# A change to a kernel

A Trainium2 kernel in raw Bass. Each change is traced through the code before it is run; then its result is given, and at the end why.

## The inputs

The reference program's inputs, by name, type and shape:

~~~text
x: float32 [2, 2048, 512]
cond_2048: float32 [2, 1024]
mask_BxSx1_fk1: float32 [2, 2048, 1]
L0_cond_ln_w: float32 [512]
L0_cond_ln_b: float32 [512]
L0_cond_Wq: float32 [512, 512]
L0_cond_bq: float32 [512]
L0_cond_Wk: float32 [512, 512]
L0_cond_bk: float32 [512]
L0_cond_Wv: float32 [512, 512]
L0_cond_bv: float32 [512]
L0_cond_W_emb: float32 [1024, 1024]
L0_cond_b_emb: float32 [1024]
L0_cond_ln2_w: float32 [512]
L0_cond_ln2_b: float32 [512]
L0_cond_W_out: float32 [512, 512]
L0_cond_b_out: float32 [512]
~~~

## The kernel

This version passes the check below. Parts that the changes do not touch are left out, as marked.

~~~python
from contextlib import ExitStack
import concourse.bass as bass
from concourse import mybir
F32 = mybir.dt.float32
F32R = mybir.dt.float32r
U32 = mybir.dt.uint32
I32 = mybir.dt.int32
ALU = mybir.AluOpType
ACT = mybir.ActivationFunctionType
AX_X = mybir.AxisListType.X
P = 128
EPS = 1e-5
MASK_PENALTY = 1e6
RSQRT_SEED = 0x5F3759DF
def cond_linear_attention(nc, x, cond, mask, ln_w, ln_b, wq, bq, wk, bk, wv, bv, w_emb, b_emb,
                          ln2_w, ln2_b, w_out, b_out, out):
    B, S, D = x.shape
    TE = cond.shape[1]
    DH = 64
    NB = D // P
    NT = 4
    T = S // P
# ... lines 23 to 25 left out
    YS = 2 * P
# ... lines 27 to 35 left out
    LNW, LNB, LN2W, LN2B, BEMB = 0, NB, 2 * NB, 3 * NB, 4 * NB
    COND = BEMB + 2 * NB
    MASK = COND + B * NTE
    ROWS = MASK + B * T
# ... lines 40 to 42 left out
    HT = 12
# ... lines 44 to 47 left out
    with ExitStack() as ctx:
# ... lines 49 to 52 left out
        ps = ctx.enter_context(nc.psum_tensor("ps", [P, 8, 512], F32))
        KB, QB, TB, OB, ZB, YB, YTB = 0, 1, 2, 3, 4, 5, 7
# ... lines 55 to 57 left out
        wv_mod = sb("wv_mod", [P, NB, D])
        bk_all, bq_all, bo_all = (sb(n, [P, D]) for n in ("bk_all", "bq_all", "bo_all"))
        ident = sb("ident", [P, P])
        part = sb("part", [P, P])
        x_in = sb("x_in", [P, XR, D])
        zT_hi, zT_lo = sb("zT_hi", [P, 2, NB, P], F32R), sb("zT_lo", [P, 2, NB, P], F32R)
        kf = sb("kf", [P, T, D])
# ... lines 65 to 76 left out
        cols = sb("cols", [P, ROWS])
        lnb_w = sb("lnb_w", [P, NB])
# ... lines 79 to 85 left out
        def stat_tiles(n):
            return {"raw": sb(n + "_raw", [P, NT, 6]), "mv": sb(n + "_mv", [P, NT, 2]),
# ... lines 88 to 91 left out
        def in_psum(st, bank, at):
            mv = ps[:, bank, at:at + 2 * NT].rearrange("p (t k) -> p t k", k=2)
            v, bits, a, b = (ps[:, bank, at + 2 * NT + NT * k:at + 3 * NT + NT * k] for k in range(4))
            return {"raw": st["raw"], "mv": mv, "v": v, "bits": bits.bitcast(U32), "y": st["y"], "a": a, "b": b}
        yst_ps = [in_psum(yst[k], QB, 64 * k) for k in range(2)]
        xst_ps = [in_psum(xst, bank, 128) for bank in (QB, YB)]
# ... lines 98 to 104 left out
        def h_hi(m):
            if m < HT:
                return (zm_hi, ek_hi)[m % 2][:, HI - 1, :]
            return zT_hi[:, m % 4].rearrange("p f c -> p (f c)") if m % 4 < 2 else wk_hi[:, m % 4 - 2, :]
        def h_lo(m):
            if m < HT:
                return (zm_lo, ek_lo)[m % 2][:, LO - 1, :]
            return zT_lo[:, m % 4].rearrange("p f c -> p (f c)") if m % 4 < 2 else wk_lo[:, m % 4 - 2, :]
        def y_of(m):
            return y[:, m % YR, :] if m < T else kf[:, m - T, :]
        def y_bank(m):
            return QB if T <= m < T + YF and m % 2 else YB
        def yt_bank(m):
            return ps[:, KB if m >= T and m % 2 == 0 else YTB, :]
        def u_of(m):
            if m >= T:
                return yt_bank(m)
            return u[:] if m < HT or m % 2 == 0 else y[:, 4, :]
        def th_of(m):
            if m >= T:
                return (th, u)[m % 2][:]
            return th[:] if m < HT or m % 2 == 0 else y[:, 5, :]
        def o_bank(m):
            return ps[:, OB if m < HT or m % 2 else ZB, :]
        def res_of(m):
            return res[:, m % RR, :] if m < 2 * T - XR else x_in[:, m - 2 * T + XR, :]
        def z_bank(m):
            return ps[:, YTB if m == 1 else ZB, :]
        def masked_by_act(n):
            return n >= 3 and n % 2 == 1
        def flat(t):
# ... lines 136 to 142 stand in the diff
        ln_rows = eq[0:FIRST, 15, 0:P]
# ... lines 144 to 150 stand in the diff
            k_ps k_sum k_max q_ps q_sum q_max q_shift q_exp kmT_ps kcol_ok kmax_ps
            k_shift k_exp ek_hi_ok ek_lo_ok zm_ok zm_hi_ok zm_lo_ok g_ps g_done gT_a gT_d den_sum den_ok
            att_ps den_ps rz_ok att_step
            eqT_ps eqT_ok eqT1_ps eqT1_ok y_ps y_rec y_ok ystat y_norm y_mom y_step yn_ok yn_late ynT_ps u_ok th_ok h_ok h_hi_ok h_lo_ok
            o_ps o_ok res_b""".split()
        s = {n: sem(n) for n in names}
        x_pair = [sem(f"x_pair{j}") for j in range(XR // 2)]
        x_first = sem("x_first")
        res_in = [sem(f"res_in{t}") for t in range(RR)]
        res_late = [sem(f"res_late{t}") for t in range(XR // 2)]
        stored = [sem(f"stored{t}") for t in range(RR)]
        def blk(t, n):
            return t[:, n * P:(n + 1) * P]
        def nth_masked(b, n, by_act):
            mine = [k for k in range(T) if masked_by_act(k) == by_act]
            return b * len(mine) + mine.index(n) + 1
        def x_use(b, state, n):
# ... lines 168 to 173 left out
        def _(sp):
# ... lines 175 to 189 left out
            def spread(v, to, done):
                sp.dma_start(to, v.rearrange("(o d) -> o d", o=1).broadcast_to([P, D])).then_inc(s[done], 16)
# ... lines 192 to 194 left out
            sp.dma_start(wq_raw, wq.rearrange("(c p) n -> p c n", p=P)).then_inc(s["wq_in"], 16)
# ... lines 196 to 204 left out
            spread(bq, bq_all[:], "bq_in")
# ... lines 206 to 208 left out
            sp.dma_start(wv_mod[:], wv.rearrange("(c p) n -> p c n", p=P)).then_inc(s["wv_in"], 16)
            spread(bv, bv_all, "bias_in")
# ... lines 211 to 255 left out
        def _(act):
            def copy(o, i, done, scale=1.0):
                act.activation(o, i, ACT.Copy, scale=scale).then_inc(s[done], 1)
            def ln_weight(f):
                return cols[:, LNW + f:LNW + f + 1]
            for v, at in ((ln_w, LNW), (ln_b, LNB)):
# ... lines 262 to 270 left out
            def zT_high(b, n):
# ... lines 272 to 275 left out
                copy(flat(zT_hi[:, n % 2]), z_bank(m), "zT_hi_ok")
            def exp_q(b, n):
                act.wait_ge(s["q_shift"], T * b + n + 1)
                if b:
                    act.wait_ge(s["eqT_ps"], n + 1)
                elif n < NB:
                    act.wait_ge(s["wq_lo_ok"], n + 1)
                act.activation(eq[:, n, :], qs[:, n % 2, :], ACT.Exp).then_inc(s["q_exp"], 1)
            def exp_k(b, n):
                act.wait_ge(s["k_shift"], T * b + n + 1)
                act.activation(kf[:, n, :], kf[:, n, :], ACT.Exp).then_inc(s["k_exp"], 1)
# ... lines 287 to 291 left out
            def ek_high(b, n):
                act.wait_ge(s["k_exp"], T * b + n + 1)
                place_free(b, n)
                copy(ek_hi[:, n % HI, :], kf[:, n, :], "ek_hi_ok")
            def zm_high(b, n):
# ... lines 297 to 306 left out
                copy(zm_hi[:, n % HI, :], x_in[:, at, :], "zm_hi_ok")
            def state_steps(b, last=lambda n: None):
# ... lines 309 to 314 left out
                for j in (0, 2):
                    act.wait_ge(s["g_done"], (NB - 1) * b + j + 1)
                    copy(gT[:, j, :], ps[:, j, :], "gT_a")
            def sums_out(b):
                act.wait_ge(s["den_sum"], b + 1)
                copy(den[:], ps[:, YB, :], "den_ok")
            def turned_q(n):
# ... lines 322 to 324 left out
                copy(flat(eqT[:, n % 2]), ps[:, TB, :], "eqT_ok")
            def turned_q_in_place(n):
                act.wait_ge(s["eqT1_ps"], n + 1)
                copy(eq[:, n, :], ps[:, TB if n < T - 1 else KB, :], "eqT1_ok")
# ... lines 329 to 332 left out
            def scale_shift(m):
                act.wait_ge(s["ynT_ps"], m + 1)
                if m >= T:
                    act.wait_ge(s["h_lo_ok"], m - 1)
                    for f in range(NB):
                        act.activation(blk(th_of(m), f), blk(yt_bank(m), f), ACT.Silu, bias=ab[:, 1, 1, f:f + 1],
# ... lines 339 to 348 left out
                if m:
                    act.wait_ge(s["h_lo_ok"], m if m <= HT else m - 1)
                act.activation(th_of(m), u_of(m), ACT.Tanh).then_inc(s["th_ok"], 1)
            def h_high(m):
# ... lines 353 to 362 left out
                copy(h_hi(m), th_of(m), "h_hi_ok")
            act.wait_ge(s["part_ok"], 1)
            act.activation(rz[:], part[:, 0:NB], ACT.Tanh).then_inc(s["table_ok"], 1)
            act.wait_ge(s["cols_ok"], 1)
            def wk_high(f):
                copy(wk_hi[:, f, :], wk_raw[:, f, :], "wk_hi_ok", ln_weight(f))
            def wq_high(f):
                copy(wq_hi[:, f, :], wq_raw[:, f, :], "wq_hi_ok", ln_weight(f))
            act.wait_ge(s["wk_in0"], 16)
            wk_high(0)
            wk_high(1)
            normalise_x(0, 0)
            normalise_x(0, 1)
            zT_high(0, 0)
            act.wait_ge(s["wk_in1"], 16)
            wk_high(2)
            wk_high(3)
            zT_high(0, 1)
            act.wait_ge(s["wq_in"], 16)
# ... lines 382 to 389 stand in the diff
                if 2 <= n + 1 < T:
                    zT_high(0, n + 1)
                if 4 <= n + 2 < T:
                    normalise_x(0, n + 2)
                if n:
                    if n - 1 < T - 2:
                        exp_q(0, n - 1)
                if n == 2:
                    act.wait_ge(s["cols_ok"], 2)
                    act.activation(semb_t[:], cols[:, COND:MASK], ACT.Tanh, scale=0.5).then_inc(s["sig_ok"], 1)
                if 2 <= n < 2 + NB:
                    if n == 2:
                        act.wait_ge(s["wo_in"], 16)
                    copy(wo_hi[:, n - 2, :], wo_raw[:, n - 2, :], "wo_hi_ok")
# ... lines 404 to 422 stand in the diff
            zT_high(1, 0)
            sums_out(0)
            normalise_x(1, 1)
            turned_q(0)
            for t in range(T):
                if t + 1 < T:
                    zT_high(1, t + 1)
                if t + 1 < T:
                    turned_q(t + 1)
                if t >= NT:
                    normalise_y(t - NT)
                if t >= 5:
                    h_high(t - 5)
                if t:
                    exp_q(1, t - 1)
                if t < NT:
                    normalise_x(1, t + 2)
# ... lines 440 to 443 left out
                if NT <= t < T - 2:
                    normalise_x(1, t + 2)
                if t >= NT:
                    scale_shift(t - NT)
            h_high(HT - 1)
            zm_high(1, 0)
            normalise_y(HT + 1)
            exp_k(1, 0)
            ek_high(1, 0)
            zm_high(1, 1)
            exp_k(1, 1)
            ek_high(1, 1)
            scale_shift(HT)
            exp_q(1, T - 1)
            def last_outputs(n):
                if n == 1:
# ... lines 460 to 466 stand in the diff
                    normalise_y(HT + 3)
                if n == 9:
                    scale_shift(HT + 2)
                if n == 11:
                    h_high(HT + 2)
            state_steps(1, last_outputs)
            sums_out(1)
            turned_q_in_place(T - 2)
            turned_q_in_place(T - 1)
            scale_shift(HT + 3)
            h_high(HT + 3)
            normalise_y(T)
            normalise_y(T + 1)
            scale_shift(T)
            scale_shift(T + 1)
            h_high(T)
# ... lines 483 to 490 left out
        def _(pool):
# ... lines 492 to 495 left out
            for f in range(NB):
                pool.wait_ge(s["wq_scaled"], f + 1)
                pool.tensor_tensor(wq_lo[:, f, :], wq_scaled[:, f, :], wq_hi[:, f, :].bitcast(F32),
                                   ALU.subtract).then_inc(s["wq_lo_ok"], 1)
            def q_shift(b, n):
                pool.wait_ge(s["q_max"], T * b + n + 1)
                q_heads = qs[:, n % 2, :].rearrange("p (h d) -> p h d", h=H)
                pool.tensor_tensor(q_heads, q_heads, qmax[:, n % 2, :].unsqueeze(2).broadcast_to([P, H, DH]),
                                   ALU.subtract).then_inc(s["q_shift"], 1)
            def h_low(m):
                pool.wait_ge(s["h_hi_ok"], m + 1)
                if 2 <= m < HT:
                    pool.wait_ge(s["o_ps"], m - 1)
                elif m >= T:
                    pool.wait_ge(s["o_ps"], m - 3)
                pool.tensor_tensor(h_lo(m), th_of(m), h_hi(m).bitcast(F32), ALU.subtract).then_inc(s["h_lo_ok"], 1)
            def add_bias(m):
# ... lines 513 to 516 left out
                pool.tensor_tensor(res_of(m), res_of(m), bo_all[:], ALU.add).then_inc(s["res_b"], 1)
            steps_done = [0]
            def y_root(m):
# ... lines 520 to 523 left out
                st, of, tiles = yst[c % 2], slice(0, end - first), slice(first, end)
# ... lines 525 to 529 left out
                root, r = st["y"][:, of].bitcast(F32), y_r[:, tiles]
                for k in range(3):
                    step(pool.tensor_tensor(st["b"][:, of], st["v"][:, of], root, ALU.mult))
                    step(pool.tensor_tensor(st["a"][:, of], st["b"][:, of], root, ALU.mult))
                    step(pool.tensor_scalar(st["b"][:, of], st["a"][:, of], -0.5, 1.5, ALU.mult, ALU.add))
                    step(pool.tensor_tensor(r, st["b"][:, of], root, ALU.mult))
                    root = r
                step(pool.tensor_tensor(st["a"][:, of], st["mv"][:, of, 0], r, ALU.mult))
                pool.tensor_scalar(y_shift[:, tiles], st["a"][:, of], -1.0, None, ALU.mult).then_inc(s["y_norm"], 1)
            for n in range(T):
                q_shift(0, n)
                if 2 <= n < 2 + NB:
                    f = n - 2
                    pool.wait_ge(s["wo_hi_ok"], f + 1)
                    pool.tensor_tensor(wo_lo[:, f, :], wo_raw[:, f, :], wo_hi[:, f, :].bitcast(F32),
                                       ALU.subtract).then_inc(s["wo_lo_ok"], 1)
            pool.wait_ge(s["bias_in"], 32)
            for t in range(T):
                if t >= 5:
                    h_low(t - 5)
                    add_bias(t - 5)
                if t == T - 1:
# ... lines 552 to 559 stand in the diff
            y_root(T + 1)
            h_low(T - 1)
            y_root(T + 3)
            for m in range(T, 2 * T):
                h_low(m)
                if m == T + 1:
                    y_root(T + 5)
                add_bias(m - 1)
            add_bias(2 * T - 1)
        @block.vector
        def _(dve):
            def carry():
                dve.memset(go[:], 0.0)
            steps_of = {"xstat": 0, "ystat": 0}
            def tile_stats(src, st, t, step):
                steps_of[step] += 1
                dve.bn_stats(st["raw"][:, t, :], src).then_inc(s[step], 1)
            def finish_part(k, st, tiles, r, shift, step, done):
                def link(ins):
                    steps_of[step] += 1
                    ins.then_inc(s[step], 1)
                def here():
                    dve.wait_ge(s[step], steps_of[step])
                of = slice(0, tiles)
                here()
                if k == 0:
                    carry()
                    for t in range(tiles):
                        link(dve.bn_aggr(st["mv"][:, t, :], st["raw"][:, t, :]))
                    here()
                    link(dve.tensor_scalar(st["v"][:, of], st["mv"][:, of, 1], EPS, None, ALU.add))
                    here()
                    link(dve.tensor_scalar(st["bits"][:, of], st["v"][:, of].bitcast(U32), 1, None, ALU.logical_shift_right))
# ... lines 593 to 608 stand in the diff
                return yst[0] if b and c == 0 else xst
            def x_tile_stats(b, n):
                at, landed, value = x_use(b, 0, n)
                dve.wait_ge(landed, value)
                c = nth_chunk(XC[b:b + 1], 0, n) - 1
                first, _ = XC[b][c]
                tile_stats(x_in[:, at, :], xst_of(b, c), n - first, "xstat")
            def x_finish(b, c, parts=range(4)):
                first, end = XC[b][c]
                of = slice(first, end)
                for k in parts:
                    finish_part(k, xst_of(b, c), end - first, x_r[:, of], x_shift[:, of], "xstat", "x_norm")
            def x_masked(b, c):
                first, end = XC[b][c]
                of = slice(first, end)
                m = cols[:, MASK + T * b + first:MASK + T * b + end]
                dve.wait_ge(s["x_norm"], nth_chunk(XC, b, first))
                dve.tensor_tensor(xm_r[:, of], x_r[:, of], m, ALU.mult).then_inc(s["xm_ok"], 1)
                dve.scalar_tensor_tensor(out=xm_shift[:, of], in0=x_shift[:, of], scalar=1.0, in1=m,
                                         op0=ALU.add, op1=ALU.mult).then_inc(s["xm_ok"], 1)
# ... lines 629 to 640 left out
            def zT_low(b, n):
                dve.wait_ge(s["zT_hi_ok"], T * b + n + 1)
                dve.tensor_tensor(flat(zT_lo[:, n % 2]), z_bank(T * b + n), flat(zT_hi[:, n % 2]).bitcast(F32),
                                  ALU.subtract).then_inc(s["zT_lo_ok"], 1)
            def k_tile(b, n):
                m = T * b + n
                dve.wait_ge(s["k_ps"], m + 1)
                dve.scalar_tensor_tensor(out=kf[:, n, :], in0=ps[:, OB if m == 1 else KB, :], scalar=pen[:, m:m + 1],
                                         in1=bk_all[:], op0=ALU.add, op1=ALU.add).then_inc(s["k_sum"], 1)
                if n:
                    dve.wait_ge(s["k_sum"], m + 1)
                    if n > 1:
                        dve.wait_ge(s["k_max"], (T - 1) * b + n - 1)
                    dve.tensor_tensor(km[:], kf[:, 0, :] if n == 1 else km[:], kf[:, n, :],
                                      ALU.max).then_inc(s["k_max"], 1)
            def q_add(b, n):
# ... lines 657 to 660 left out
                dve.tensor_tensor(qs[:, n % 2, :], ps[:, TB if m in (1, T - 1) else QB, :], bq_all[:], ALU.add).then_inc(s["q_sum"], 1)
            def q_top(b, n):
                m = T * b + n
                dve.wait_ge(s["q_sum"], m + 1)
                dve.tensor_reduce(qmax[:, n % 2, :], qs[:, n % 2, :].rearrange("p (h d) -> p h d", h=H), AX_X,
                                  ALU.max).then_inc(s["q_max"], 1)
            def keys_top(b):
                dve.wait_ge(s["kmT_ps"], b + 1)
                dve.tensor_reduce(kcol[:], ps[:, YB, :].rearrange("p (j c) -> p j c", j=NB), AX_X,
                                  ALU.max).then_inc(s["kcol_ok"], 1)
            def masked_z(b, n):
                at, landed, value = x_use(b, 1, n)
                dve.wait_ge(landed, value)
                dve.wait_ge(s["xm_ok"], 2 * nth_chunk(XC, b, n))
                dve.tensor_scalar(x_in[:, at, :], x_in[:, at, :], xm_r[:, n:n + 1], xm_shift[:, n:n + 1],
                                  ALU.mult, ALU.add).then_inc(s["zm_ok"], 1)
# ... lines 677 to 681 left out
            def zm_low(b, n):
# ... lines 683 to 685 left out
                dve.tensor_tensor(zm_lo[:, n % LO, :], x_in[:, at, :], zm_hi[:, n % HI, :].bitcast(F32),
                                  ALU.subtract).then_inc(s["zm_lo_ok"], 1)
            def k_less_max(b, n):
                dve.wait_ge(s["kmax_ps"], b + 1)
                dve.tensor_tensor(kf[:, n, :], kf[:, n, :], ps[:, YB + 1, :], ALU.subtract).then_inc(s["k_shift"], 1)
            def ek_low(b, n):
                dve.wait_ge(s["ek_hi_ok"], T * b + n + 1)
                place_free(b, n)
                dve.tensor_tensor(ek_lo[:, n % LO, :], kf[:, n, :], ek_hi[:, n % HI, :].bitcast(F32),
                                  ALU.subtract).then_inc(s["ek_lo_ok"], 1)
            def state_steps(b, beside=lambda n: None):
                for n in range(T):
# ... lines 698 to 700 left out
                    if n + 3 < T:
                        k_less_max(b, n + 3)
                        if not masked_by_act(n + 3):
                            masked_z(b, n + 3)
# ... lines 705 to 711 left out
            def condition_scale():
                dve.wait_ge(s["embT_ps"], 1)
                for b in range(B):
                    dve.tensor_tensor(emb_cols[:, b, :], ps[:, YTB, 0:2 * B * NB].rearrange("p (c b) -> p b c", b=B)[:, b, :],
                                      cols[:, BEMB:BEMB + 2 * NB], ALU.add).then_inc(s["embc_ok"], 1)
                dve.wait_ge(s["embc_ok"], B)
                for b in range(B):
                    for k, w in ((0, LN2W), (1, LN2B)):
                        dve.scalar_tensor_tensor(out=ab[:, b, k, :], in0=emb_cols[:, b, 0:NB], scalar=1.0,
                                                 in1=cols[:, w:w + NB], op0=ALU.add, op1=ALU.mult).then_inc(s["ab_step"], 1)
                    dve.wait_ge(s["ab_step"], 4 * b + 2)
                    dve.tensor_tensor(ab[:, b, 1, :], ab[:, b, 1, :], emb_cols[:, b, NB:2 * NB],
                                      ALU.add).then_inc(s["ab_step"], 1)
                    if b == 0:
                        dve.wait_ge(s["ab_step"], 3)
                        dve.tensor_scalar(ab[:, b], ab[:, b], 0.5, None, ALU.mult).then_inc(s["ab_step"], 1)
            def att_blocks(b):
                dve.wait_ge(s["den_ps"], b + 1)
                dve.reciprocal(rz[:], ps[:, YB, 0:2 * NB].rearrange("p (q o) -> p q o", o=2)[:, :, 0]).then_inc(s["rz_ok"], 1)
                dve.wait_ge(s["rz_ok"], b + 1)
                dve.wait_ge(s["att_ps"], b + 1)
                for h in range(2):
                    r = slice(DH * h, DH * h + DH)
                    dve.tensor_tensor(att[r, :, DH * h:DH * h + DH],
                                      ps[r, YB + 1, :].rearrange("p (q h d) -> p q h d", q=NB, h=2)[:, :, h, :],
                                      rz[r, :].unsqueeze(2).broadcast_to([DH, NB, DH]), ALU.mult).then_inc(s["att_step"], 1)
            def y_tile(m):
# ... lines 739 to 747 left out
                dve.tensor_tensor(y_of(m).rearrange("p (q h d) -> p q h d", q=NB, h=2),
                                  tile[:, :, 0:P].rearrange("p q (h d) -> p q h d", h=2),
                                  rec_m.unsqueeze(3).broadcast_to([P, NB, 2, DH]), ALU.mult).then_inc(s["y_ok"], 1)
# ... lines 751 to 755 left out
            def y_finish(m, parts=range(4)):
                c = nth_chunk(YC, m // T, m % T) - 1
                first, end = (YC[0] + YC[1])[c]
                if m % T == end - 1:
                    of = slice(first, end)
                    if m >= T and first == YF - 2 and 3 in parts:
                        dve.wait_ge(s["y_norm"], c)
                    for k in parts:
                        finish_part(k, (yst if m < T else yst_ps)[c % 2], end - first, y_r[:, of], y_shift[:, of], "ystat", "y_norm")
            def y_moments(m):
                c = nth_chunk(YC, 1, m % T) - 1
                first, end = (YC[0] + YC[1])[c]
                if m % T == end - 1:
                    st = yst[c % 2]
# ... lines 770 to 773 left out
                    for t in range(end - first):
                        steps_of["ystat"] += 1
                        dve.bn_aggr(st["mv"][:, t, :], st["raw"][:, t, :]).then_inc(s["ystat"], 1)
                    dve.wait_ge(s["ystat"], steps_of["ystat"])
                    of = slice(0, end - first)
                    steps_of["ystat"] += 1
                    dve.tensor_scalar(st["v"][:, of], st["mv"][:, of, 1], EPS, None, ALU.add).then_inc(s["ystat"], 1)
                    dve.wait_ge(s["ystat"], steps_of["ystat"])
                    steps_of["ystat"] += 1
                    dve.tensor_scalar(st["bits"][:, of], st["v"][:, of].bitcast(U32), 1, None,
                                      ALU.logical_shift_right).then_inc(s["ystat"], 1)
                    dve.wait_ge(s["ystat"], steps_of["ystat"])
                    dve.tensor_scalar(st["y"][:, of], st["bits"][:, of], -1.0, float(RSQRT_SEED), ALU.mult,
                                      ALU.add).then_inc(s["y_mom"], 1)
            def normalise_late(m):
                dve.wait_ge(s["y_norm"], nth_chunk(YC, m // T, m % T))
                dve.tensor_scalar(y_of(m), y_of(m), y_r[:, m % SR:m % SR + 1], y_shift[:, m % SR:m % SR + 1],
                                  ALU.mult, ALU.add).then_inc(s["yn_late"], 1)
            def silu(m):
# ... lines 793 to 798 stand in the diff
                dve.tensor_tensor(res_of(m), o_bank(m), res_of(m), ALU.add).then_inc(s["o_ok"], 1)
            dve.memset(part[:], 1.0 / 32).then_inc(s["part_ok"], 1)
            dve.memset(att[:], 0.0).then_inc(s["att0"], 1)
            dve.memset(semb, 0.0).then_inc(s["semb_step"], 1)
            dve.wait_ge(s["att0"], 1)
            dve.memset(att[0:DH, :, P:P + 1], 1.0).then_inc(s["att0"], 1)
            dve.memset(att[DH:P, :, P + 1:P + 2], 1.0).then_inc(s["att0"], 1)
            dve.memset(ones[:], 1.0).then_inc(s["ones_ok"], 1)
            dve.wait_ge(s["ident_ok"], 1)
            dve.tensor_reduce(pick[:], ident[:].rearrange("p (g c) -> p c g", c=32)[:, 0:B, :], AX_X,
                              ALU.add).then_inc(s["pick_ok"], 1)
            x_tile_stats(0, 0)
            x_tile_stats(0, 1)
            dve.wait_ge(s["vec_ps"], 1)
            dve.tensor_copy(cols[:, 0:FIRST], ps[:, YB, 0:FIRST]).then_inc(s["cols_ok"], 1)
            x_finish(0, 0)
            dve.wait_ge(s["cols_ok"], 1)
            def weight_low(lo, raw, hi, step, f):
                dve.wait_ge(s[step + "_hi_ok"], f + 1)
                dve.scalar_tensor_tensor(out=lo[:, f, :], in0=raw[:, f, :], scalar=cols[:, LNW + f:LNW + f + 1],
                                         in1=hi[:, f, :].bitcast(F32), op0=ALU.mult,
                                         op1=ALU.subtract).then_inc(s[step + "_lo_ok"], 1)
            weight_low(wk_lo, wk_raw, wk_hi, "wk", 0)
            weight_low(wk_lo, wk_raw, wk_hi, "wk", 1)
            zT_low(0, 0)
            weight_low(wk_lo, wk_raw, wk_hi, "wk", 2)
            weight_low(wk_lo, wk_raw, wk_hi, "wk", 3)
            zT_low(0, 1)
            for f in range(NB):
                x_tile_stats(0, 2 + f)
            x_finish(0, 1)
            dve.wait_ge(s["vec_ps"], 2)
            dve.tensor_copy(cols[:, FIRST:ROWS], ps[:, YB + 1, 0:ROWS - FIRST]).then_inc(s["cols_ok"], 1)
            dve.wait_ge(s["cols_ok"], 2)
            dve.tensor_scalar(pen[:], cols[:, MASK:ROWS], 1.0, MASK_PENALTY, ALU.subtract, ALU.mult).then_inc(s["pen_ok"], 1)
            dve.wait_ge(s["bk_in"], 16)
            dve.wait_ge(s["kb_ps"], 1)
            dve.tensor_tensor(bk_all[:], bk_all[:], ps[:, YB, :], ALU.add).then_inc(s["bk_ok"], 1)
            dve.wait_ge(s["bk_ok"], 1)
            dve.wait_ge(s["pen_ok"], 1)
            k_tile(0, 0)
# ... lines 840 to 846 stand in the diff
            q_top(0, 0)
            dve.tensor_tensor(lnb_w[:], cols[:, LNB:LNB + NB], cols[:, LNW:LNW + NB], ALU.subtract).then_inc(s["lnbw_ok"], 1)
            x_part(0, 0)
            q_add(0, 1)
            zT_low(0, 3)
            q_top(0, 1)
            k_tile(0, 2)
            q_add(0, 2)
            q_top(0, 2)
            x_part(0, 1)
            zT_low(0, 4)
            x_part_end(0, 1)
# ... lines 859 to 864 stand in the diff
                if 10 <= n < 10 + len(XC[0]):
# ... lines 866 to 872 stand in the diff
                if n == 3:
                    x_part_end(0, 2)
                    x_part(0, 3)
                    x_part_end(0, 3)
                if n == 3:
                    dve.wait_ge(s["sig_ok"], 1)
                    dve.scalar_tensor_tensor(out=semb_t[:], in0=semb_t[:], scalar=1.0, in1=cols[:, COND:MASK],
                                             op0=ALU.add, op1=ALU.mult).then_inc(s["semb_step"], 1)
                    dve.wait_ge(s["semb_step"], 2)
                    dve.tensor_scalar(semb[:, :, 0:B], semb_t[:].rearrange("p (b t) -> p t b", b=B), 0.5, None,
                                      ALU.mult).then_inc(s["semb_ok"], 1)
                if n == 9:
                    dve.wait_ge(s["bias_in"], 32)
                    dve.wait_ge(s["bv_ps"], 1)
                    dve.tensor_tensor(bv_all, bv_all, ps[:, YB + 1, :], ALU.add).then_inc(s["row_ok"], 1)
                    dve.wait_ge(s["row_ok"], 1)
                    dve.tensor_scalar(bv_all, bv_all, 1.0 / D, None, ALU.mult).then_inc(s["row_ok"], 1)
                    dve.wait_ge(s["row_ok"], 2)
                if 10 <= n < 10 + NB:
                    f = n - 10
                    dve.scalar_tensor_tensor(out=wv_mod[:, f, :], in0=wv_mod[:, f, :],
                                             scalar=cols[:, LNW + f:LNW + f + 1], in1=bv_all,
                                             op0=ALU.mult, op1=ALU.add).then_inc(s["wv_ok"], 1)
# ... lines 896 to 914 stand in the diff
                if n in (12, 14):
                    x_finish(1, 0, (n - 12, n - 11))
            state_steps(0, next_tokens)
            zT_low(1, 0)
            x_finish(1, 1)
            x_masked(1, 0)
            x_masked(1, 1)
            att_blocks(0)
            for t in range(T):
                if t >= 6:
                    out_tile(t - 6)
                if t + 1 < T:
                    zT_low(1, t + 1)
                if t >= 5:
                    silu(t - 5)
                if t % NT < 3:
                    x_part(1, t)
                k_tile(1, t)
                if t < T - 1:
                    q_add(1, t)
                    q_top(1, t)
# ... lines 936 to 947 left out
            out_tile(HT - 2)
            masked_z(1, 0)
            k_less_max(1, 0)
            masked_z(1, 1)
            k_less_max(1, 1)
            zm_low(1, 0)
            q_add(1, T - 1)
            ek_low(1, 0)
            q_top(1, T - 1)
            out_tile(HT - 1)
            zm_low(1, 1)
            ek_low(1, 1)
            k_less_max(1, 2)
            masked_z(1, 2)
            silu(HT)
            def last_outputs(n):
# ... lines 964 to 972 stand in the diff
            y_tile(T + 1)
            y_raw(T)
            y_raw(T + 1)
            y_moments(T + 1)
            silu(HT + 3)
            y_tile(T + 2)
            y_raw(T + 2)
            out_tile(HT)
            y_tile(T + 3)
            y_raw(T + 3)
            y_moments(T + 3)
            out_tile(HT + 1)
            out_tile(HT + 2)
            y_tile(T + 4)
            y_tile(T + 5)
            y_raw(T + 4)
# ... lines 989 to 1008 left out
            for k, bank in enumerate((o_bank(m), ps[:, YB, :])):
                c = slice(HD * k, HD * k + HD)
                dve.wait_ge(s["o_ps"], m + 1 + k)
                dve.tensor_tensor(res_of(m)[:, c], bank[:, c], res_of(m)[:, c], ALU.add).then_inc(s["o_ok"], 1)
        @block.tensor
        def _(pe):
# ... lines 1015 to 1051 left out
                if m == T - 1:
                    pe.wait_ge(s["q_sum"], 2)
                elif m >= 2:
                    pe.wait_ge(s["q_sum"], m if m > 2 else 1)
                if b and n == 0:
                    pe.wait_ge(s["gT_d"], 1)
                if m == 0:
                    pe.wait_ge(s["x_norm"], 2)
                for f in blocks:
                    if m == 0:
                        pe.wait_ge(s["wq_lo_ok"], f + 1)
                    last = split_product(ps[:, TB if m in (1, T - 1) else QB, :], (zT_hi[:, n % 2, f, :], zT_lo[:, n % 2, f, :]),
                                         (wq_hi[:, f, :], wq_lo[:, f, :]), f == 0, f == NB - 1)
                if NB - 1 in blocks:
                    last.then_inc(s["q_ps"], 1)
            def key_bias(f):
                last = pe.matmul(ps[:, YB, :], cols[:, LNB + f:LNB + f + 1].broadcast_to([P, P]), wk_raw[:, f, :],
# ... lines 1069 to 1081 stand in the diff
                for t in range(NTE):
                    last = pe.matmul(ps[32 * (t % 4):32 * (t % 4) + 32, YTB, :], semb[:, t, :], wemb[NTE * h + t],
                                     start=(t < 4), stop=(t >= 4))
                last.then_inc(s["emb_ps"], 1)
            def condition_columns():
                pe.wait_ge(s["emb_ok"], 2)
                for k in range(2 * NB):
                    last = pe.matmul(ps[:, YTB, B * k:B * k + B], blk(emb_rows[k // NB], k % NB), pick[:], start=True, stop=True)
                last.then_inc(s["embT_ps"], 1)
            def turn_kmax(b):
                pe.wait_ge(s["k_max"], (T - 1) * (b + 1))
                if b:
                    pe.wait_ge(s["y_ok"], T)
                for j in range(NB):
                    last = turn(blk(ps[:, YB, :], j), blk(km, j))
                last.then_inc(s["kmT_ps"], 1)
            def spread_kmax(b):
                pe.wait_ge(s["kcol_ok"], b + 1)
                for j in range(NB):
                    last = turn(blk(ps[:, YB + 1, :], j), kcol[:, j:j + 1].broadcast_to([P, P]))
                last.then_inc(s["kmax_ps"], 1)
            def sum_exponentials():
                for r in range(0, T, 4):
                    for k in range(4):
                        last = pe.matmul(ps[32 * k:32 * k + 32, YB, :], ones[:], kf[:, r + k, :], start=(r == 0), stop=(r == T - 4))
# ... lines 1107 to 1145 left out
            def products_att(b):
# ... lines 1147 to 1149 left out
                for q in range(NB):
                    for f in range(NB):
                        for h in range(2):
                            r, c = slice(DH * h, DH * h + DH), slice(q * P + DH * h, q * P + DH * h + DH)
                            last = pe.matmul(ps[r, YB + 1, c], gT[:, f, c], wv_mod[:, f, c], start=(f == 0), stop=(f == NB - 1))
                last.then_inc(s["att_ps"], 1)
                pe.wait_ge(s["den_ok"], b + 1)
                for q in range(NB):
                    last = pe.matmul(ps[:, YB, 2 * q:2 * q + 2], blk(den, q), part[:, 0:2], start=True, stop=True)
                last.then_inc(s["den_ps"], 1)
            def product_y(m):
# ... lines 1161 to 1171 left out
                for q in range(NB):
                    bank, at = y_bank(m) + q // 2, (q % 2) * YS
                    last = pe.matmul(ps[:, bank, at:at + YW], eqT[:, m % 2, q, :] if m < T else blk(eq[:, m - T, :], q),
# ... lines 1175 to 1194 left out
            def product_out(m):
                pe.wait_ge(s["h_lo_ok"], m + 1)
# ... lines 1197 to 1202 left out
                if m == 2 * T - 1:
                    pe.wait_ge(s["y_ok"], 2 * T)
                    for k, bank in enumerate((o_bank(m), ps[:, YB, :])):
                        c = slice(HD * k, HD * k + HD)
                        for f in range(NB):
                            last = split_product(bank[:, c], (blk(h_hi(m), f), blk(h_lo(m), f)),
# ... lines 1209 to 1211 left out
                for f in range(NB):
                    last = split_product(o_bank(m), (blk(h_hi(m), f), blk(h_lo(m), f)),
                                         (wo_hi[:, f, :], wo_lo[:, f, :]), f == 0, f == NB - 1)
                last.then_inc(s["o_ps"], 1)
            pe.wait_ge(s["ident_ok"], 1)
            pe.wait_ge(s["ln_in"], 2 * 16)
            turn(ps[:, YB, 0:FIRST], ln_rows).then_inc(s["vec_ps"], 1)
            pe.wait_ge(s["cols_ok"], 1)
            pe.wait_ge(s["wk_in0"], 16)
            key_bias(0)
            turn_z(0, 0)
            turn_z(0, 1)
            product_k(0, 0)
            product_k(0, 1)
            pe.wait_ge(s["vec_in"], 5 * 16)
            turn(ps[:, YB + 1, 0:ROWS - FIRST], vec_rows).then_inc(s["vec_ps"], 1)
            key_bias(1)
            pe.wait_ge(s["wk_in1"], 16)
# ... lines 1230 to 1241 stand in the diff
                if n + 1 < T:
                    turn_z(0, n + 1)
                product_k(0, n)
                if n < T - 2:
                    product_q(0, n)
# ... lines 1247 to 1256 stand in the diff
            condition(1)
            turn_kmax(0)
            product_q(0, T - 2, range(2))
            spread_kmax(0)
            product_q(0, T - 2, range(2, NB))
            product_q(0, T - 1)
            pe.wait_ge(s["ones_ok"], 1)
            for n in range(T):
                product_g(0, n)
            turn_z(1, 0)
            sum_exponentials()
            pe.wait_ge(s["pick_ok"], 1)
            condition_columns()
            products_att(0)
            turn_q(0)
            for t in range(T):
                if t + 1 < T:
# ... lines 1274 to 1343 left out
~~~

## The check

Each version is built for the chip and then run in the instruction-level simulator with its race detector on. The run must end, and the outputs must be finite and agree with the reference within bounds. A version can fail by a data race, a semaphore race, a deadlock, NaN or inf, wrong values, a read of memory that it has not written, or a refusal by the build. The simulator fills memory that was never written with NaN and refuses most reads of bytes that still belong to an earlier tile.

## Change 1, to the kernel above

~~~diff
--- before.py
+++ after.py
@@ -136,7 +136,7 @@
             return t.rearrange("p f c -> p (f c)")
         wk_raw, wq_raw, wo_raw = y[:, 0:4], kf[:, 4:8], eq[:, 6:10]
         wq_scaled = eq[:, 0:4]
-        bias_part, bv_all = kf[:, 15, :], kf[:, 14, :]
+        bv_all = kf[:, 14, :]
         wemb = [eq[:, 10 + t, :] for t in range(4)] + [kf[:, 10 + t, :] for t in range(4)] + \
             [y[:, 4, :], y[:, 5, :], res[:, 0, :], res[:, 1, :], res[:, 2, :], flat(eqT[:, 0]), flat(eqT[:, 1]), u[:]]
         emb_rows = [th[:], flat(eqT[:, 0])]
@@ -144,7 +144,7 @@
         vec_rows = eq[0:ROWS - FIRST, 15, P:2 * P]
         semb = eq[:, 15, 2 * P:4 * P].rearrange("p (t c) -> p t c", t=NTE)
         names = """table_ok ln_in vec_in wk_in0 wk_in1 wq_in wv_in wo_in bk_in bq_in bias_in ident0 ident_ok part_ok ones_ok pick_ok
-            vec_ps cols_ok lnbw_ok kb_ps bq_part bq_copy bq_ps bv_part bv_copy bv_ps bk_ok bq_ok row_ok
+            vec_ps cols_ok lnbw_ok kb_ps bq_ps bv_ps bk_ok bq_ok row_ok
             wk_hi_ok wk_lo_ok wq_hi_ok wq_scaled wq_lo_ok wv_ok wo_hi_ok wo_lo_ok
             sig_ok semb_step semb_ok emb_ps emb_ok embT_ps embc_ok ab_step att0 wemb_in0 wemb_in1
             pen_ok xstat x_norm xm_ok z_ok zm_act zT_ps zT_hi_ok zT_lo_ok
@@ -382,8 +382,6 @@
             for f in range(NB):
                 wq_high(f)
                 copy(wq_scaled[:, f, :], wq_raw[:, f, :], "wq_scaled", ln_weight(f))
-            act.wait_ge(s["bq_part"], 1)
-            copy(bias_part, ps[:, YTB, :], "bq_copy")
             normalise_x(0, 2)
             normalise_x(0, 3)
             for n in range(T):
@@ -404,19 +402,15 @@
                 if n == 11:
                     act.wait_ge(s["emb_ps"], 1)
                     copy(emb_rows[0], ps[:, YTB, :], "emb_ok")
-                if n == 8:
-                    act.wait_ge(s["bv_part"], 1)
-                    copy(bias_part, ps[:, YTB, :], "bv_copy")
             for n in range(2):
                 zm_high(0, n)
                 exp_k(0, n)
                 ek_high(0, n)
-            exp_q(0, T - 2)
             act.wait_ge(s["emb_ps"], 2)
             copy(emb_rows[1], ps[:, YTB, :], "emb_ok")
             def next_tokens(n):
-                if n == 1:
-                    exp_q(0, T - 1)
+                if n in (1, 2):
+                    exp_q(0, T - 3 + n)
                 if n == T - 1:
                     normalise_x(1, 0)
             state_steps(0, next_tokens)
@@ -460,7 +454,7 @@
                     h_high(HT)
                 if n == 3:
                     scale_shift(HT + 1)
-                if n == 5:
+                if n == 6:
                     h_high(HT + 1)
                 if n == 7:
                     normalise_y(HT + 2)
@@ -552,8 +546,6 @@
                     h_low(HT - 1)
                     add_bias(HT - 1)
                 q_shift(1, t)
-            for m in range(HT, T - 1):
-                h_low(m)
             pool.wait_ge(s["g_ps"], 2 * T)
             for m in range(HT, T - 1):
                 add_bias(m)
@@ -593,16 +585,25 @@
                     here()
                     link(dve.tensor_scalar(st["y"][:, of], st["bits"][:, of], -1.0, float(RSQRT_SEED), ALU.mult, ALU.add))
                     return
-                root = st["y"][:, of].bitcast(F32) if k == 1 else r
-                link(dve.tensor_tensor(st["b"][:, of], st["v"][:, of], root, ALU.mult))
+                v, a, root = st["v"][:, of], st["a"][:, of], st["y"][:, of].bitcast(F32)
+                if k == 1:
+                    link(dve.tensor_tensor(st["b"][:, of], v, root, ALU.mult))
+                    here()
+                    link(dve.tensor_tensor(a, st["b"][:, of], root, ALU.mult))
+                    return
+                if k == 2:
+                    link(dve.scalar_tensor_tensor(out=st["b"][:, of], in0=a, scalar=-10 / 3, in1=a, op0=ALU.add, op1=ALU.mult))
+                    here()
+                    link(dve.scalar_tensor_tensor(out=r, in0=st["b"][:, of], scalar=5.0, in1=root, op0=ALU.add, op1=ALU.mult))
+                    return
+                link(dve.tensor_tensor(st["b"][:, of], v, r, ALU.mult))
                 here()
-                link(dve.scalar_tensor_tensor(out=st["a"][:, of], in0=st["b"][:, of], scalar=-0.5, in1=root, op0=ALU.mult, op1=ALU.mult))
+                link(dve.scalar_tensor_tensor(out=a, in0=st["b"][:, of], scalar=-0.5 * 0.375 ** 3, in1=r, op0=ALU.mult, op1=ALU.mult))
                 here()
-                link(dve.scalar_tensor_tensor(out=r, in0=st["a"][:, of], scalar=1.5, in1=root, op0=ALU.add, op1=ALU.mult))
-                if k == 3:
-                    here()
-                    dve.scalar_tensor_tensor(out=shift, in0=st["mv"][:, of, 0], scalar=-1.0, in1=r,
-                                             op0=ALU.mult, op1=ALU.mult).then_inc(s[done], 1)
+                link(dve.scalar_tensor_tensor(out=r, in0=a, scalar=1.5 * 0.375, in1=r, op0=ALU.add, op1=ALU.mult))
+                here()
+                dve.scalar_tensor_tensor(out=shift, in0=st["mv"][:, of, 0], scalar=-1.0, in1=r,
+                                         op0=ALU.mult, op1=ALU.mult).then_inc(s[done], 1)
             def xst_of(b, c):
                 if b == 0 and c:
                     return xst_ps[min(c, 2) - 1]
@@ -793,6 +794,10 @@
                 dve.wait_ge(s["th_ok"], m + 1)
                 dve.scalar_tensor_tensor(out=th_of(m), in0=th_of(m), scalar=1.0, in1=u_of(m),
                                          op0=ALU.add, op1=ALU.mult).then_inc(s["h_ok"], 1)
+            def h_low(m):
+                dve.wait_ge(s["h_hi_ok"], m + 1)
+                dve.wait_ge(s["h_lo_ok"], m)
+                dve.tensor_tensor(h_lo(m), th_of(m), h_hi(m).bitcast(F32), ALU.subtract).then_inc(s["h_lo_ok"], 1)
             def out_tile(m):
                 dve.wait_ge(s["o_ps"], m + 1)
                 dve.wait_ge(s["res_b"], m + 1)
@@ -840,7 +845,7 @@
             k_tile(0, 1)
             dve.wait_ge(s["bq_in"], 16)
             dve.wait_ge(s["bq_ps"], 1)
-            dve.tensor_tensor(bq_all[:], bq_all[:], ps[:, YB + 1, :], ALU.add).then_inc(s["bq_ok"], 1)
+            dve.tensor_tensor(bq_all[:], bq_all[:], ps[:, YTB, :], ALU.add).then_inc(s["bq_ok"], 1)
             dve.wait_ge(s["bq_ok"], 1)
             zT_low(0, 2)
             q_add(0, 0)
@@ -859,6 +864,8 @@
             for n in range(3, T):
                 if 3 < n < T - 1:
                     zT_low(0, n + 1)
+                if n == 4:
+                    k_tile(0, n)
                 if n > 3:
                     x_part(0, n)
                     x_part_end(0, n)
@@ -866,7 +873,8 @@
                     x_masked(0, n - 10)
                 if n == T - 2:
                     dve.wait_ge(s["wv_ok"], NB)
-                k_tile(0, n)
+                if n != 4:
+                    k_tile(0, n)
                 if n < T - 2:
                     q_add(0, n)
                     q_top(0, n)
@@ -896,19 +904,19 @@
             masked_z(0, 0)
             masked_z(0, 1)
             keys_top(0)
+            masked_z(0, 2)
             k_less_max(0, 0)
             k_less_max(0, 1)
             zm_low(0, 0)
             q_add(0, T - 2)
             ek_low(0, 0)
-            q_top(0, T - 2)
             zm_low(0, 1)
+            k_less_max(0, 2)
             ek_low(0, 1)
             q_add(0, T - 1)
-            masked_z(0, 2)
-            k_less_max(0, 2)
-            q_top(0, T - 1)
             def next_tokens(n):
+                if n < 2:
+                    q_top(0, T - 2 + n)
                 if n in (11, 13, 15):
                     x_tile_stats(1, n - 11)
                     x_tile_stats(1, n - 10)
@@ -964,9 +972,15 @@
                 if 1 <= n < 5:
                     y_finish(T - 1, (n - 1,))
                 if n == 5:
+                    h_low(HT)
+                if n == 6:
                     silu(HT + 1)
+                if n == 8:
+                    h_low(HT + 1)
                 if n == 10:
                     silu(HT + 2)
+                if n == 12:
+                    h_low(HT + 2)
             state_steps(1, last_outputs)
             att_blocks(1)
             y_tile(T)
@@ -1069,13 +1083,11 @@
                                  start=(f == 0), stop=(f == NB - 1))
                 if f == NB - 1:
                     last.then_inc(s["kb_ps"], 1)
-            def bias_parts(by, raw, done):
+            def bias_sum(bank, by, raw, done):
                 for f in range(NB):
-                    last = pe.matmul(ps[32 * f:32 * f + 32, YTB, :], by[:, f:f + 1].broadcast_to([P, 32]), raw[:, f, :],
-                                     start=True, stop=True)
+                    last = pe.matmul(ps[:, bank, :], by[:, f:f + 1].broadcast_to([P, P]), raw[:, f, :],
+                                     start=(f == 0), stop=(f == NB - 1))
                 last.then_inc(s[done], 1)
-            def bias_sum(done):
-                pe.matmul(ps[:, YB + 1, :], part[:], bias_part, start=True, stop=True).then_inc(s[done], 1)
             def condition(h):
                 pe.wait_ge(s["semb_ok"], 1)
                 pe.wait_ge(s[f"wemb_in{h}"], 16 * NTE)
@@ -1230,12 +1242,8 @@
             key_bias(2)
             key_bias(3)
             pe.wait_ge(s["wq_in"], 16)
-            bias_parts(cols[:, LNB:LNB + NB], wq_raw, "bq_part")
             product_q(0, 0)
-            pe.wait_ge(s["bq_copy"], 1)
-            pe.wait_ge(s["part_ok"], 1)
-            pe.wait_ge(s["cols_ok"], 2)
-            bias_sum("bq_ps")
+            bias_sum(YTB, cols[:, LNB:LNB + NB], wq_raw, "bq_ps")
             turn_z(0, 2)
             product_q(0, 1)
             for n in range(2, T):
@@ -1247,10 +1255,8 @@
                 if n == 7:
                     pe.wait_ge(s["lnbw_ok"], 1)
                     pe.wait_ge(s["wv_in"], 16)
-                    bias_parts(lnb_w, wv_mod, "bv_part")
-                if n == 8:
-                    pe.wait_ge(s["bv_copy"], 1)
-                    bias_sum("bv_ps")
+                    pe.wait_ge(s["cols_ok"], 2)
+                    bias_sum(YB + 1, lnb_w, wv_mod, "bv_ps")
                 if n == 9:
                     condition(0)
             pe.wait_ge(s["emb_ok"], 1)
~~~

### Trace

**Step 1, hunks in order.**
- `bias_part` (kf[:,15]) goes, as do semaphores `bq_part bq_copy bv_part bv_copy`.
- ACT loses the copies and waits for both.
- `exp_q(0, T-2)` and `exp_q(0, T-1)` move to ACT steps 1 and 2 of `state_steps(0, ...)`.
- `h_high(HT+1)` moves from step 5 to step 6.
- GpSimd loses `h_low` for m = 12..14; DVE gains `h_low` at steps 5, 8 and 12.
- `finish_part` gets a higher-order first step (k = 1, 2) and a scaled Newton step (k = 3), on `st` tiles v, a, b, y and on r.
- `bq_all` now adds bank YTB. `k_tile(0, 4)` moves ahead of `x_part(0, 4)`. `masked_z`, `k_less_max` and `q_top` move around `state_steps(0)`.
- PE: `bias_sum` accumulates four matmuls, into YTB for bq and YB+1 for bv.

**Step 2, names.** The removed increments were `bq_part`, `bv_part` (PE) and `bq_copy`, `bv_copy` (ACT). Their waits go with them. No printed line still names `bias_part` or these semaphores.

**Step 3, bias sums.** The old pair wrote per-quadrant sums and then multiplied by `part` = 1/32, giving the sum over 128 rows. The new one contracts each 128-row block, f = 0 with `start=True`, f = 3 with `stop`, in one bank, so the sum is equal. Is YTB free? Its earlier tenant is `z_bank(1)`, read by `zT_high(0,1)` and `zT_low(0,1)`. `product_k(0,1)` consumes both halves before this point; its waits are left out. The old `bias_parts` wrote the same bank earlier still. The dropped `cols_ok >= 2` guarded YB+1, now guarded by `pe.wait_ge(s["cols_ok"], 2)` at n == 7. The dropped `part_ok` still reaches the den matmul: it waits `den_ok` from ACT, and ACT waited `part_ok` first. LNB columns are covered by `cols_ok >= 1`.

**Step 4, wq_raw under `k_tile(0, 4)`.** It is kf[:, 4:8]. The moved `k_tile` writes kf[:,4] after `k_ps >= 5`. PE issues `bias_sum` before `product_k(0, 4)`, and the Trainium skill's TensorE page says matmuls complete in program order. So the bias read is done.

**Step 5, moved q work.** DVE step 0 runs `q_top(0,14)`, step 1 `q_top(0,15)`; GpSimd `q_shift` follows `q_max` 15 and 16; ACT runs `exp_q` at steps 1 and 2. Both `q_add` calls precede `state_steps`; the last loop exponential is `exp_q(0,13)`, so qs[:,0] and qs[:,1] are both released beforehand. DVE never waits on the later exponentials in the printed lines, so no cycle shows.

**Step 6, `h_low` on two engines.** `h_lo_ok` is now raised by GpSimd for m = 0..11, by DVE for 12, 13, 14 and by GpSimd again from 15. Can increments swap? DVE m = 12 waits `h_lo_ok >= 12`, which is all of GpSimd's. GpSimd m = 15 waits `h_hi_ok >= 16`; that copy follows `silu(HT + 3)`, issued on DVE after `h_low(HT+2)`, and DVE is a strict FIFO. The ACT side's `h_high` wait line is left out.
Is there a cycle? ACT step 3 `scale_shift(13)` waits `h_lo_ok >= 12`; DVE step 6 does `silu(13)`; ACT step 6 `h_high(13)`; DVE step 8 `h_low(13)`. ACT step 9 `scale_shift(14)` waits 13, given by DVE step 5. DVE step 10 `silu(14)`, ACT step 11, DVE step 12. All go forward. PE's placement of `product_out(12)` is left out.

**Step 7, arithmetic of `finish_part`.** With a = v·y², the third-order factor is (15 − 10a + 3a²)/8 = 0.375(a² − 10a/3 + 5). k = 2 forms b = (a − 10/3)·a, r = (b + 5)·y, so r is the estimate over 0.375. k = 3 forms b = v·r, a = −0.5·0.375³·b·r, r = (a + 0.5625)·r. That equals 0.375r(1.5 − 0.5v(0.375r)²). The formula is right, and every dependent pair has `here()` between.

**Step 8, where those operands live.** `in_psum` puts mv, v, bits, a and b in `ps[:, bank, ...]`; only raw and y remain in SBUF. `xst_of(0, c)` returns `xst_ps[min(c, 2) - 1]` for c ≥ 1, and `y_finish` uses `yst_ps` for m ≥ T.
The new lines one at a time for `x_finish(0, 1)`, bank QB (tiles 2..5, offsets from 128):
- k = 1: v (PSUM) × y (SBUF); b (PSUM) × y (SBUF). One PSUM input each.
- k = 2, first: `scalar_tensor_tensor(out=st["b"][:, of], in0=a, scalar=-10 / 3, in1=a, ...)`. Here a is columns 128 + 8 + 8 = 144..147 of QB. Both tensor inputs are in PSUM.
- k = 2, second: b (PSUM), y (SBUF).
- k = 3: v with r, b with r, a with r, mv with r; r is `x_r`, outside `in_psum`.
The Trainium skill's PSUM page allows a VectorE instruction at most one tensor input from PSUM; with two, the second is read as zeros and nothing is reported. The scalar −10/3 is an immediate and does not count. Both names being the same bytes is no listed exception.
Every line of the replaced Newton code paired a PSUM tile with y or r.

**Step 9, what the bad operand would yield.** If it is accepted and zero is read, b = 0 and r = 5y, where about 2.667y was wanted. The estimate is then 1.875 times too large, and the Newton step gives 1.875(1.5 − 0.5·3.516) ≈ −0.48 of the true value: wrong sign and size for tiles 2..5 of batch 0, hence wrong z. This is reached on every schedule, since `x_finish(0, 1)` runs all four parts. If the operand rule is enforced when the instruction is built, the build stops first.

**Step 10, weighing.** The bias sums, the moved exponentials and the split `h_low` show no fault in the printed lines. The certain fault is the k = 2 instruction with in0 and in1 both in PSUM, built for `xst_ps` and met ahead of anything at run time. It breaks an operand rule of the engine, so a refusal by the build is the likeliest first failure. Wrong values come next, should the build let it through, and a pass only if neither build nor simulator holds the rule.

Verdict before the run: the build refuses it (chance of passing: 22 in 100).

### Result

The version was refused by the build.

~~~text
AssertionError: scalar_tensor_tensor: in0 and in1 cannot both be in PSUM; an instruction reads at most one non-scalar input from PSUM (copy one to SBUF first)
  line 561, in cond_linear_attention: @block.vector
  line 834, in _: x_finish(0, 1)
  line 621, in x_finish: finish_part(k, xst_of(b, c), end - first, x_r[:, of], x_shift[:, of], "xstat", "x_norm")
  line 595, in finish_part: link(dve.scalar_tensor_tensor(out=st["b"][:, of], in0=a, scalar=-10 / 3, in1=a, op0=ALU.add, op1=ALU.mult))
~~~

## Trying a fix

Step 8 of the trace found this fault. Its first k = 2 instruction is the refused line 595, which passes `a` as `in0` and `in1`. Line 834, `x_finish(0, 1)`, selects `xst_ps[0]`, so both are in PSUM. The square's operand must be in SBUF. `r` is there, and the replaced Newton code already wrote it at k = 1.

~~~diff
--- before.py
+++ after.py
@@ -590,8 +590,8 @@
                     link(dve.tensor_tensor(st["b"][:, of], v, root, ALU.mult))
                     here()
-                    link(dve.tensor_tensor(a, st["b"][:, of], root, ALU.mult))
+                    link(dve.tensor_tensor(r, st["b"][:, of], root, ALU.mult))
                     return
                 if k == 2:
-                    link(dve.scalar_tensor_tensor(out=st["b"][:, of], in0=a, scalar=-10 / 3, in1=a, op0=ALU.add, op1=ALU.mult))
+                    link(dve.scalar_tensor_tensor(out=st["b"][:, of], in0=r, scalar=-10 / 3, in1=r, op0=ALU.add, op1=ALU.mult))
                     here()
                     link(dve.scalar_tensor_tensor(out=r, in0=st["b"][:, of], scalar=5.0, in1=root, op0=ALU.add, op1=ALU.mult))
~~~

The product v·y² now waits in `r`, so the square reads SBUF twice, and every other `finish_part` instruction has at most one PSUM input. The `here()` at the start of k = 2 covers the read, and the next `here()` precedes the overwrite of `r`. No count or space changes. The early write of `r` repeats the old k = 1. The remaining risk is a race or wait cycle among the moved `h_low` calls, which the build refusal hid. Chance of passing: 79 in 100.

The patched version passed the check.

The run confirms that the square with both inputs in `r` builds and passes, and that the moved `h_low` calls bring no race or wait cycle that the check finds; the patched version was not run on a chip. The patch cures the fault, adds no order and gives up nothing of the change. "The square's operand must be in SBUF" is too strict: one of the two inputs may stay in PSUM. The lines that allocate `x_r` and `y_r` are left out, so the place of `r` is not printed; that the build accepts `r` as both inputs bears out that it is in SBUF.

## Why change 1 failed

The Trainium skill's PSUM page sets the limit for a VectorE instruction: one tensor input from PSUM. Before the change, for the sets made by `in_psum`, each Newton instruction with two tensor inputs paired a PSUM tile with `root` or `r`, and the shift paired `mv` with `r`; `root` and `r` are in SBUF. `x_finish(0, 0)` is accepted because `xst_of(0, 0)` returns `xst`, whose tiles come from `sb`.

On a chip. The build refuses this version, so no program exists and nothing reaches a chip.

The trace in hindsight. Step 8 decided it: it checked the new lines one at a time against the place of each tile. Recounted, its columns 144 to 147 hold, as do 1.875 and about -0.48 in step 9; no run produced those values.

Step 3's "the sum over 128 rows" is loose: the old pair gave the sum over all four 128-row blocks, which is what the new `bias_sum` accumulates.

Step 10 left open whether the build holds the rule; the message settles that it does. The patched version keeps the moved bias sums, exponentials and `h_low`, so the check accepts them together. Step 3 rested partly on left-out waits of `product_k`, step 6 on the left-out wait of `h_high` and the place of `product_out`. No second fault showed.

To carry over. When an arithmetic rewrite of a helper changes which tiles a VectorE instruction takes as its two tensor inputs, a square of one tile included, check every set of buffers the helper is called with: a set in PSUM allows only one tensor input from there.
